# A change to a kernel

A Trainium2 kernel in raw Bass. Each change is traced through the code before it is run; then its result is given, and at the end why.

## The inputs

The reference program's inputs, by name, type and shape:

~~~text
x: float32 [1, 2048, 256]
ctx_1024: float32 [1, 1601, 256]
mask_1x1xSxS2_ff0: float32 [1, 1, 2048, 1601]
mask_BxS2_bk0: bool [1, 1601]
L0_attn_Wq: float32 [256, 256]
L0_attn_Wk: float32 [256, 256]
L0_attn_Wv: float32 [256, 256]
L0_attn_Wo: float32 [256, 256]
L0_attn_rel: float32 [16, 129]
L0_attn_ln_gamma: float32 [256]
L0_attn_ln_beta: float32 [256]
L0_xattn_wq: float32 [256, 256]
L0_xattn_bq: float32 [256]
L0_xattn_wk: float32 [256, 256]
L0_xattn_bk: float32 [256]
L0_xattn_wv: float32 [256, 256]
L0_xattn_bv: float32 [256]
L0_xattn_wo: float32 [256, 256]
L0_xattn_bo: float32 [256]
L0_ffn_w_gate: float32 [768, 256]
L0_ffn_w_up: float32 [768, 256]
L0_ffn_w_down: float32 [256, 768]
L1_attn_w_qkv: float32 [256, 768]
L1_attn_b_qkv: float32 [768]
L1_attn_w_out: float32 [256, 256]
L1_attn_b_out: float32 [256]
L1_xattn_Wq: float32 [256, 256]
L1_xattn_bq: float32 [256]
L1_xattn_Wkv: float32 [512, 256]
L1_xattn_bkv: float32 [512]
L1_xattn_qn_w: float32 [16]
L1_xattn_qn_b: float32 [16]
L1_xattn_kn_w: float32 [16]
L1_xattn_kn_b: float32 [16]
L1_xattn_Wo: float32 [256, 256]
L1_xattn_bo: float32 [256]
L1_ffn_Wg: float32 [256, 8]
L1_ffn_W1: float32 [8, 256, 1024]
L1_ffn_W2: float32 [8, 1024, 256]
~~~

## The kernel

This version passes the check below. Parts that the changes do not touch are left out, as marked.

~~~python
from contextlib import ExitStack
import concourse.bass as bass
from concourse import mybir
from concourse.alu_op_type import AluOpType as ALU
FP32 = mybir.dt.float32
BF16 = mybir.dt.bfloat16
INT32 = mybir.dt.int32
UINT8 = mybir.dt.uint8
ACT = mybir.ActivationFunctionType
AX = mybir.AxisListType
P = 128
T = 2048
D = 256
FT = D // P
NT = T // P
TC = 1601
CT = -(-TC // P)
H = 16
DH = D // H
BANK = 512
CHUNK = 1024
PARTS = 3
# ... lines 23 to 27 left out
def cols_of(n, size=BANK):
    return [(c, min(c + size, n)) for c in range(0, n, size)]
class Mem:
# ... lines 31 to 41 left out
    def sb(self, name, shape, dtype=FP32):
        return self.stack.enter_context(self.nc.sbuf_tensor(f"{self.tag}_{name}", shape, dtype))
    def ps(self, name, shape, dtype=FP32):
        return self.stack.enter_context(self.nc.psum_tensor(f"{self.tag}_{name}", shape, dtype))
    def sem(self, name):
        self.sems.append(self.nc.alloc_semaphore(f"{self.tag}_{name}"))
# ... lines 48 to 51 left out
        ps = [m.ps(f"ps{b}", [P, BANK]) for b in range(2)]
        turned = m.sem("turned")
# ... lines 54 to 75 left out
def project_split(nc, tag, jobs, v_job, scan=None):
    R = 4
    with ExitStack() as st:
        m = Mem(nc, st, tag)
        ps = [m.ps(f"ps{b}", [P, BANK]) for b in range(R)]
        pv = [m.ps(f"pv{b}", [P, BANK]) for b in range(2)]
        whole = [m.sb(f"whole{b}", [P, BANK]) for b in range(2)]
        rest = [m.sb(f"rest{b}", [P, BANK]) for b in range(R)]
        parts = [m.sb(f"parts{b}", [P, PARTS, BANK], BF16) for b in range(R)]
# ... lines 85 to 109 left out
        with nc.Block() as block:
# ... lines 111 to 125 left out
            def _(act):
# ... lines 127 to 131 left out
                for n, (j, f, lo, hi) in enumerate(work):
                    w = hi - lo
                    if j[0] is None:
                        src = j[1][:, f, lo:hi]
                    else:
                        act.wait_ge(done, n + 1)
                        src = ps[n % R][:, 0:w]
# ... lines 139 to 174 left out
            def _(pool):
                for n, (j, f, lo, hi) in enumerate(work):
                    w = hi - lo
                    pool.wait_ge(second, n + 1)
                    pool.tensor_tensor(parts[n % R][:, 2, 0:w], rest[n % R][:, 0:w],
                                       parts[n % R][:, 1, 0:w], ALU.subtract).then_inc(third, 1)
            @block.sync
            def _(sp):
                for n, (j, f, lo, hi) in enumerate(work):
                    sp.wait_ge(third, n + 1)
                    for t in range(PARTS):
                        at = PARTS - 1 - t if j[6] else t
                        sp.dma_start(j[5][f * P:(f + 1) * P, at, lo:hi],
                                     parts[n % R][:, t, 0:hi - lo]).then_inc(stored[n % R], 16)
# ... lines 189 to 195 stand in the diff
    rows_e = rows_m + PARTS
    loads = 8 + (mode == "rel")
    def rows_of(kt):
        return min(P, nk - kt * P)
# ... lines 200 to 255 stand in the diff
    for k in range(H):
        START.append(START[-1] + sum(map(is_slot, plan(k))))
# ... lines 258 to 263 stand in the diff
        k = h - 1 if isinstance(h, int) else 4
        slots = [e for e in plan(k) if is_slot(e)]
        return start_of(h - 1) + max(n for n, e in enumerate(slots) if e[:2] == ("unit", 1)) + 1
    def out_turned(h):
        k = h + 1 if isinstance(h, int) else 4
        slots = [e for e in plan(k) if is_slot(e)]
        return start_of(h + 1) + slots.index(("out", 1)) + 1
    with ExitStack() as st:
        m = Mem(nc, st, tag)
        q_exp = [m.sb(f"q_exp{b}", [P, T], BF16) for b in range(2)]
# ... lines 274 to 280 stand in the diff
        max_neg = m.sb("max_neg", [P, NT])
        max_rest = m.sb("max_rest", [P, NT])
        max_bf = m.sb("max_bf", [P, P], BF16)
        max_row = m.sb("max_row", [PARTS * NT, P], BF16)
# ... lines 285 to 292 stand in the diff
        max_in = [m.sem(f"max_in{b}") for b in range(2)]
        row_in = [m.sem(f"row_in{b}") for b in range(2)]
        consts = m.sem("consts")
        key_in = m.sem("key_in")
        v_set = m.sem("v_set")
        passed = m.sem("passed")
        v_tail = m.sem("v_tail")
        v_in = m.sem("v_in")
        scored = m.sem("scored")
        expd = m.sem("expd")
        pv_done = m.sem("pv_done")
        filled = m.sem("filled")
        emptied = m.sem("emptied")
        neg_done = m.sem("neg_done")
        cut = m.sem("cut")
# ... lines 308 to 314 stand in the diff
        def per_head(body):
            def program(eng, looped=H // 2 - 1):
                for h in (0, 1):
                    body(eng, h, 0, h)
                with eng.Fori(1, looped) as pair:
                    for b in range(2):
                        body(eng, 2 * pair + b, pair, b)
# ... lines 322 to 329 stand in the diff
                def operands(q, k, sem, h):
                    for dst, src, order in ((q, q_dram, (0, 1, 0)), (k, k_dram, (1, 2, 2))):
                        head = src[bass.ds(h * DH, DH), :, :]
                        sp.dma_start(dst[0:3 * DH, :], head.rearrange("d t n -> (d t) n")).then_inc(sem, 16)
                        for n, t in enumerate(order):
                            sp.dma_start(dst[(3 + n) * DH:(4 + n) * DH, :], head[:, t, :]).then_inc(sem, 16)
                def load_exp(h, b):
# ... lines 337 to 349 stand in the diff
                        sp.dma_start(q_exp[b][rows_m + t:rows_m + t + 1, :].rearrange("o (i q) -> o i q", i=NT),
                                     max_row[t * NT:(t + 1) * NT, :]).then_inc(row_in[b], 16)
                if mode == "row":
                    sp.wait_ge(consts, n_consts)
                    for k in k_max + k_exp:
                        sp.dma_start(k[PAIRS:PAIRS + 1, :], key_row).then_inc(key_in, 16)
# ... lines 356 to 360 left out
                def body(sp, h, pair, b):
# ... lines 362 to 365 left out
                    if k + 3 < H:
                        load_max(h + 3, 1 - b)
                per_head(body)(sp, H // 2 - 2)
            @block.tensor
            def _(pe):
# ... lines 371 to 479 stand in the diff
                        everything(False)
# ... lines 481 to 483 left out
                    everything(False)
# ... lines 485 to 508 stand in the diff
            @block.vector
            def _(dve):
                dve.memset(max_part[:, :, :], -3.0e38).then_inc(consts, 1)
                for k in k_exp:
                    dve.memset(k[PAIRS:rows_e, :], 1.0).then_inc(consts, 1)
# ... lines 514 to 527 stand in the diff
                        dve.tensor_reduce(max_neg[:, :], max_part[:, :, :], op=ALU.max, axis=AX.X,
                                          negate=True).then_inc(neg_done, 1)
                def keep_row(h, pair, b, slot, bank):
# ... lines 531 to 538 stand in the diff
                    dve.wait_ge(filled, slot + 1)
                    turned_o = bank[:, :].rearrange("q (i c) -> q i c", i=NT)
                    dve.reciprocal(denom[:, :], turned_o[:, :, DH]).then_inc(denoms, 1)
                    dve.wait_ge(denoms, h + 1)
                    dve.tensor_tensor(o_tok[:, :, bass.ds(h * DH, DH)], turned_o[:, :, 0:DH],
                                      denom[:, :].unsqueeze(2).broadcast_to([P, NT, DH]),
# ... lines 545 to 566 stand in the diff
                    pool.memset(v_head[b][:, :, :], 0.0).then_inc(v_set, 1)
                pool.wait_ge(v_set, 2)
                for b in range(2):
                    pool.memset(v_head[b][:, :, DH:DH + 1], 1.0).then_inc(v_set, 1)
# ... lines 571 to 577 stand in the diff
                        pool.tensor_copy(v_head[b][0:nk - full * P, full, 0:DH],
                                         v_sb[0:nk - full * P, full, bass.ds(h * DH, DH)]).then_inc(v_tail, 1)
                        pool.wait_ge(v_tail, h + 1)
                        pool.sem_inc(passed, 1)
                    pool.tensor_copy(v_head[b][:, 0:full, 0:DH],
                                     v_sb[:, 0:full, bass.ds(h * DH, DH)]).then_inc(v_in, 1)
                def split_max(h):
                    pool.wait_ge(neg_done, h + 1)
                    at_least(pool, row_sb, h)
                    pool.sem_inc(passed, 1)
                    pool.tensor_copy(max_bf[:, 0:NT], max_neg[:, :]).then_inc(cut, 1)
                    pool.wait_ge(cut, 4 * h + 1)
                    pool.tensor_tensor(max_rest[:, :], max_neg[:, :], max_bf[:, 0:NT],
                                       ALU.subtract).then_inc(cut, 1)
                    pool.wait_ge(cut, 4 * h + 2)
                    pool.sem_inc(passed, 1)
                    pool.tensor_copy(max_bf[:, NT:2 * NT], max_rest[:, :]).then_inc(cut, 1)
# ... lines 595 to 604 left out
def project_norm(nc, tag, x_tok, src_fm=None, w=None, bias=None, ones=None, resid=1.0, eps=LN_EPS,
                 out=None, addend=None):
    out = x_tok if out is None else out
    KF = 0 if src_fm is None else src_fm.shape[1]
    with ExitStack() as st:
        m = Mem(nc, st, tag)
        ps = [m.ps(f"ps{b}", [P, BANK]) for b in range(2)] if KF else None
# ... lines 612 to 624 left out
        with nc.Block() as block:
            if KF:
                @block.tensor
                def _(pe):
                    for t in range(NT):
                        if t >= 2:
                            pe.wait_ge(summed, t - 1)
                        for k in range(KF):
                            last = pe.matmul(ps[t % 2][:, 0:D], src_fm[:, k, t * P:(t + 1) * P], w[:, k, :],
                                             start=k == 0, stop=k == KF - 1 and bias is None)
                        if bias is not None:
                            last = pe.matmul(ps[t % 2][:, 0:D], ones[0:1, :], bias[0:1, :],
# ... lines 637 to 671 left out
        lin, cen, sq, dev, inv = ([m.sb(f"{n}{b}", [P, BANK]) for b in range(2)]
                                  for n in ("lin", "cen", "sq", "dev", "inv"))
# ... lines 674 to 754 left out
        ps = [m.ps(f"ps{b}", [P, BANK]) for b in range(2)]
        step = m.sem("step")
        turned = m.sem("turned")
# ... lines 758 to 803 left out
def quantised_ffn(nc, tag, x_tok, x_fm, wg, wu, gate, magic_cell):
    X, G, U, HID, O = range(5)
# ... lines 806 to 816 left out
        ps = [m.ps(f"ps{b}", [P, BANK]) for b in range(4)]
# ... lines 818 to 956 left out
E = 8
# ... lines 958 to 964 left out
        ps, cum, tot = (m.ps(n, [P, BANK])[:, 0:NT * E].rearrange("p (t e) -> p t e", t=NT)
                        for n in ("logits", "cum", "tot"))
# ... lines 967 to 980 left out
        row = m.sb("row", [P, NT])
# ... lines 982 to 984 left out
        expd = m.sem("expd")
        iotas = m.sem("iotas")
        step = m.sem("step")
# ... lines 988 to 1014 left out
                def then(ins):
                    n[0] += 1
                    ins.then_inc(step, 1)
                    dve.wait_ge(step, n[0])
# ... lines 1019 to 1052 left out
def experts(nc, tag, x_tok, slot, back, gate_keep, w1, w2, rows_dram, res_dram, zero_done, addend, ident):
    with ExitStack() as st:
# ... lines 1055 to 1067 left out
        turned, copied, made, gelued, outed, kept = (
            m.sem(n) for n in ("turned", "copied", "made", "gelued", "outed", "kept"))
        stored = [m.sem(f"stored{b}") for b in range(2)]
        fetched, weighed = m.sem("fetched"), m.sem("weighed")
        def at_least(eng, sem, value):
            if not (isinstance(value, int) and value <= 0):
                eng.wait_ge(sem, value)
# ... lines 1075 to 1082 left out
        with nc.Block() as block:
# ... lines 1084 to 1117 left out
            def _(pe):
                def body(pe, e, pair, b):
# ... lines 1120 to 1128 left out
                    for f in range(HET):
                        at_least(pe, gelued, e * HET + f - 3)
                        for k in range(FT):
                            last = pe.matmul(ph[f % 4][:, :], w1s[b][:, k, f * P:(f + 1) * P], xfm[b][:, k, :],
# ... lines 1133 to 1135 left out
                    for t in range(CAPT):
                        at_least(pe, kept, e * CAPT + t - 1)
                        for f in range(HET):
                            last = pe.matmul(pr[t][:, :], hid[b][:, f, t * P:(t + 1) * P], w2s[b][:, f, :],
# ... lines 1140 to 1167 left out
def load(nc, tag, pairs):
    with ExitStack() as st:
        done = Mem(nc, st, tag).sem("done")
        with nc.Block() as block:
            @block.sync
            def _(sp):
                for dst, src in pairs:
                    sp.dma_start(dst, src, allow_slow_non_contiguous=True).then_inc(done, 16)
                sp.wait_ge(done, 16 * len(pairs))
def begin_load(nc, triples):
    with nc.Block() as block:
        @block.sync
        def _(sp):
            for dst, src, sem in triples:
                sp.dma_start(dst, src, allow_slow_non_contiguous=True).then_inc(sem, 16)
# ... lines 1183 to 1190 left out
    return v.rearrange("(f p) -> p f", p=P)
def row_everywhere(v):
# ... lines 1193 to 1206 stand in the diff
            def _(sp):
# ... lines 1208 to 1215 stand in the diff
                def then(ins):
                    n[0] += 1
                    ins.then_inc(step, 1)
                    dve.wait_ge(step, n[0])
                dve.wait_ge(got, 32)
                then(dve.memset(lin[:, 0, 0:P - 1], NEG))
                then(dve.tensor_scalar(lin[:, 0, P - 1:2 * P - 1], r[:, 0, 0:MAXREL], r[:, 0, MAXREL:MAXREL + 1],
                                       None, ALU.subtract))
                then(dve.memset(lin[:, 0, 2 * P - 1:W], 0.0))
                then(dve.memset(lin[:, 1, 0:P], 0.0))
# ... lines 1226 to 1236 stand in the diff
    with ExitStack() as st:
        m = Mem(nc, st, tag)
        own, every = m.sb("own", [P, 1]), m.sb("every", [P, 1])
        reduced, spread, set_ = m.sem("reduced"), m.sem("spread"), m.sem("set")
        with nc.Block() as block:
            @block.vector
            def _(dve):
                dve.tensor_reduce(own[:, :], largest[:, :], op=ALU.max, axis=AX.X).then_inc(reduced, 1)
                dve.wait_ge(spread, 1)
                dve.tensor_scalar(flag[:, :], every[0:1, :], 0.0, None, ALU.is_gt).then_inc(set_, 1)
# ... lines 1247 to 1252 left out
        step = Mem(nc, st, tag).sem("step")
# ... lines 1254 to 1259 left out
def decoder(nc, a, out, stop=99, dump=None):
    Mem.retired.clear()
    with ExitStack() as top:
# ... lines 1263 to 1270 left out
        eye, neg_eye, group_mean = (c32[:, n, :] for n in range(3))
        eye_bf, flip = c16[:, 0, :], c16[:, 1, :]
        bands = c16[:, 2:4, :]
        before, ones_sq = c16[:, 4, :], c16[:, 5, :]
# ... lines 1275 to 1286 stand in the diff
            load(nc, "l0", [(x_tok[:, :, :], x_rows),
                            (c32[:, :, :], a["const32"].rearrange("c p n -> p c n")),
                            (wide16[:, :, :], a["const16"].rearrange("c p n -> p c n"))])
            prepare(nc, "p1", [lambda d: d.tensor_copy(c16[:, :, :], wide16[:, :, :])])
        prepare(nc, "p0", [lambda d: d.memset(ones[:, :], 1.0),
# ... lines 1292 to 1298 stand in the diff
                m = Mem(nc, st, tag)
                fm = m.sb("fm", [P, FT, T])
# ... lines 1301 to 1317 left out
        with ExitStack() as st:
            m = Mem(nc, st, "a0")
            v_sb = m.sb("v_sb", [P, NT, D])
            with ExitStack() as inner:
# ... lines 1322 to 1326 left out
                load(nc, "a0l", [(w[n][:, :, :], in_major(a[name])) for n, name in
                                 enumerate(("L0_attn_WqT", "L0_attn_WkT", "L0_attn_WvT"))]
# ... lines 1329 to 1331 left out
                to_feature_major(nc, "a0t", o_tok, fm, eye, gamma, beta)
# ... lines 1333 to 1339 stand in the diff
            mask_in = [m.sem(f"mask_in{n}") for n in range(4)]
            mask_rows = a["mask_1x1xSxS2_ff0"][0, 0].rearrange("(t p) n -> p t n", p=P)
            v_sb = m.sb("v_sb", [P, CT, D])
            flag = m.sb("flag", [1, 1], INT32)
            largest = m.sb("largest", [P, NT])
            with ExitStack() as inner:
# ... lines 1346 to 1363 left out
                project_split(nc, "x0s", [(w[0], fm, T, 0.25, cols[0], q_dram, False),
                                          (w[1], ctx, TC, 1.0, cols[1], kx_dram, True)], (w[2], ctx, TC, vb, v_sb),
# ... lines 1366 to 1372 stand in the diff
            gate = m.sb("gate", [P, F0T, T])
# ... lines 1374 to 1393 left out
        with ExitStack() as st:
# ... lines 1395 to 1410 left out
            attention(nc, "a1a", T, "tri", q_dram, k_dram, v_sb, o_tok, eye, flip=flip, bands=bands,
                      ident_bf=eye_bf)
        with ExitStack() as st:
            m = Mem(nc, st, "x1")
            v_sb = m.sb("v_sb", [P, CT, D])
            key_row = m.sb("key_row", [1, TC], BF16)
# ... lines 1417 to 1450 left out
            slot, back = m.sb("slot", [P, NT], mybir.dt.uint32), m.sb("back", [P, NT], mybir.dt.uint32)
# ... lines 1452 to 1511 left out
~~~

## The check

Each version is built for the chip and then run in the instruction-level simulator with its race detector on. The run must end, and the outputs must be finite and agree with the reference within bounds. A version can fail by a data race, a semaphore race, a deadlock, NaN or inf, wrong values, a read of memory that it has not written, or a refusal by the build. The simulator fills memory that was never written with NaN and refuses most reads of bytes that still belong to an earlier tile. The race detector takes semaphore waits and drains, with what follows from them, as order. Queue order serves between TensorE's matmuls and transposes, except in the row-tile case below; on another engine it does not order a compute instruction's write after an earlier compute instruction's read, whatever the distance. It also counts as data races, when nothing orders them, two engines on one PSUM bank and 32-partition quadrant, reads included; two matmuls from different row tiles of one tiling mode into one bank and quadrant; and two Pool instructions in which different Q7 cores both read or both write the same 16 partitions, the cores being counted from each operand's start partition. A wait on an engine's compute instruction covers its earlier compute instructions. Most reads of SBUF or PSUM bytes last written under another tensor's name are refused, padding included.

## Change 1, to the kernel above

~~~diff
--- before.py
+++ after.py
@@ -189,7 +189,8 @@
                 for b in range(R):
                     sp.wait_ge(stored[b], 16 * PARTS * len(work[b::R]))
 def attention(nc, tag, nk, mode, q_dram, k_dram, v_sb, o_tok, ident, flip=None, bands=None,
-              band_dram=None, key_row=None, mask_sb=None, mask_flag=None, neg_eye=None, ident_bf=None):
+              band_dram=None, band_rows=None, key_row=None, mask_sb=None, mask_flag=None, neg_eye=None,
+              ident_bf=None, group=2):
     causal = mode in ("rel", "tri")
     KT = -(-nk // P)
     rows_m = PAIRS + (mode == "row")
@@ -200,56 +201,66 @@
     def first_q(kt):
         return kt * P if causal else 0
     def chunks(kt):
-        return [(max(lo, first_q(kt)), hi) for lo, hi in cols_of(T, CHUNK) if hi > first_q(kt)]
+        return [(max(lo, first_q(kt)), hi) for lo, hi in cols_of(T) if hi > first_q(kt)]
     STEPS = [(kt, c) for kt in range(KT) for c in chunks(kt)]
     NC = len(STEPS)
     FIRST_OF = [min(n for n, s in enumerate(STEPS) if s[0] == kt) for kt in range(KT)] + [NC]
-    UNITS = [(i, c, lo, hi) for i in range(NT)
-             for c, (lo, hi) in enumerate(cols_of((i + 1) * P if causal else nk))]
+    GROUPS = [list(range(kt, min(kt + group, KT))) for kt in range(0, KT, group)]
+    NG = len(GROUPS)
+    def key_pieces(i):
+        n = (i + 1) * P
+        return [(max(hi - BANK, 0), hi) for hi in range(n, 0, -BANK)]
+    UNITS = []
+    if causal:
+        UNITS = [("keys", i, c, lo, hi) for i in range(NT) for c, (lo, hi) in enumerate(key_pieces(i))]
+    else:
+        whole, rest = nk // BANK, nk % BANK
+        at_once = BANK // rest
+        for i0 in range(0, NT, at_once):
+            tiles = range(i0, min(i0 + at_once, NT))
+            UNITS += [("keys", i, c, c * BANK, (c + 1) * BANK) for i in tiles for c in range(whole)]
+            UNITS.append(("rest", tiles, whole, whole * BANK, nk))
     NU = len(UNITS)
-    SWITCH = 5 if causal else 9
+    SWITCH = 4 if causal else 8
     TURN = SWITCH + 2
-    weight = [T - first_q(kt) for kt in range(KT)]
-    split = NU - int(round(NU * sum(weight[:SWITCH]) / sum(weight)))
+    width = [hi - lo for _, (lo, hi) in STEPS]
+    late_steps, early_steps = range(FIRST_OF[SWITCH]), range(FIRST_OF[SWITCH], NC)
+    split = NU - int(round(NU * sum(width[n] for n in late_steps) / sum(width)))
     def shared_out(units, steps):
-        total, given, at, out = sum(weight[s] for s in steps), 0, 0, {}
-        for s in steps:
-            given += weight[s]
+        total, given, at, out = sum(width[n] for n in steps), 0, 0, {}
+        for n in steps:
+            given += width[n]
             end = round(len(units) * given / total)
-            out[s] = units[at:end]
+            out[n] = units[at:end]
             at = end
         return out
-    LATE = shared_out(list(range(split, NU)), range(SWITCH))
-    EARLY = shared_out(list(range(split)), range(SWITCH, KT))
+    LATE = shared_out(list(range(split, NU)), late_steps)
+    EARLY = shared_out(list(range(split)), early_steps)
     def plan(k):
         events = []
-        for kt in range(KT):
-            todo = []
-            if kt < SWITCH and k + 1 < H:
-                todo = [("unit", 1, u) for u in LATE[kt]]
-            if kt >= SWITCH and k + 2 < H:
-                todo = [("unit", 2, u) for u in EARLY[kt]]
-            def some(turns_left):
-                n = -(-len(todo) // turns_left)
-                events.extend(todo[:n])
-                del todo[:n]
-            chunks_here = range(FIRST_OF[kt], FIRST_OF[kt + 1])
-            for n in chunks_here:
+        for g, kts in enumerate(GROUPS):
+            steps = range(FIRST_OF[kts[0]], FIRST_OF[kts[-1] + 1])
+            for n in steps:
                 events.append(("score", n))
-                some(chunks_here[-1] - n + 2)
-            if kt > 0:
-                events.append(("v", 0, kt - 1))
-            elif k > 0:
-                events.append(("v", 1, KT - 1))
-            some(1)
-            if kt == 2 and k > 0:
+                if n in LATE and k + 1 < H:
+                    events += [("unit", 1, u) for u in LATE[n]]
+                if n in EARLY and k + 2 < H:
+                    events += [("unit", 2, u) for u in EARLY[n]]
+                if n == steps[len(steps) // 2]:
+                    if g > 0:
+                        events.append(("v", 0, g - 1))
+                    elif k > 0:
+                        events.append(("v", 1, NG - 1))
+            if 2 in kts and k > 0:
                 events.append(("out", 1))
-            if kt == TURN and k + 1 < H:
+            if TURN in kts and k + 1 < H:
                 events.append(("max", 1))
         return events
-    RING = 3
+    RING = 5
+    BANKS = 2
     PER_HEAD = NU + 2
-    assert PER_HEAD % RING == 0 and NC % 2 == 0
+    PAD = -2 * PER_HEAD % RING
+    assert 2 * NC % BANKS == 0
     def is_slot(event):
         return event[0] in ("unit", "out", "max")
     START = [NU + split + 1]
@@ -258,6 +269,11 @@
     assert all(START[k] == START[1] + (k - 1) * PER_HEAD for k in range(1, H - 1))
     def start_of(h):
         return START[h] if isinstance(h, int) else (h - 1) * PER_HEAD + START[1]
+    def bank_of(n, k):
+        return (n + PAD * (k // 2)) % RING
+    def freed_by(n, k):
+        first = START[k // 2 * 2] if k > 1 else 0
+        return n - RING + 1 if n - first >= RING or k < 2 else min(n - RING + 1 + PAD, first)
     def maxima_end(h):
         if isinstance(h, int) and h == 0:
             return NU
@@ -274,7 +290,7 @@
         k_exp = [m.sb(f"k_exp{b}", [P, nk], BF16) for b in range(2)]
         q_max = [m.sb(f"q_max{b}", [P, T], BF16) for b in range(2)]
         k_max = [m.sb(f"k_max{b}", [P, nk], BF16) for b in range(2)]
-        probs = [m.sb(f"probs{b}", [P, T]) for b in range(2)]
+        probs = [[m.sb(f"probs{b}_{n}", [P, T]) for n in range(group)] for b in range(2)]
         v_head = [m.sb(f"v_head{b}", [P, KT, 32]) for b in range(2)]
         o_sb = m.sb("o_sb", [P, BANK])
         max_part = m.sb("max_part", [P, NT, 4])
@@ -285,8 +301,10 @@
         denom = m.sb("denom", [P, NT])
         if mode == "rel":
             band_e = [m.sb(f"band_e{b}", [P, PARTS, 2 * P], BF16) for b in range(2)]
-            band_m = [m.sb(f"band_m{b}", [P, PARTS, 2 * P], BF16) for b in range(2)]
-        scores = [m.ps(f"scores{b}", [P, CHUNK]) for b in range(2)]
+        if causal:
+            band_m = [m.sb(f"band_m{b}", [P, BANK]) for b in range(2 if mode == "rel" else 1)]
+            summed_sb = m.sb("summed_sb", [P, BANK])
+        scores = [m.ps(f"scores{b}", [P, BANK]) for b in range(BANKS)]
         ring = [m.ps(f"ring{b}", [P, BANK]) for b in range(RING)]
         o_ps = m.ps("o_ps", [P, BANK])
         head_in = [m.sem(f"head_in{b}") for b in range(2)]
@@ -308,7 +326,7 @@
         row_sb = m.sem("row_sb")
         o_kept = m.sem("o_kept")
         denoms = m.sem("denoms")
-        n_consts = 3 + 4 * (mode == "row")
+        n_consts = 3 + 4 * (mode == "row") + 2 * (mode == "rel") + 2 * (mode == "tri")
         def at_least(eng, sem, value):
             if not (isinstance(value, int) and value <= 0):
                 eng.wait_ge(sem, value)
@@ -322,8 +340,8 @@
                 for h in range(2 * looped, H):
                     body(eng, h, h // 2, h % 2)
             return program
-        def known(h):
-            return h if isinstance(h, int) else 4
+        def known(h, b=0):
+            return h if isinstance(h, int) else 4 + b
         with nc.Block() as block:
             @block.sync
             def _(sp):
@@ -337,13 +355,15 @@
                     at_least(sp, scored, (h - 1) * NC)
                     operands(q_exp[b], k_exp[b], head_in[b], h)
                     if mode == "rel":
-                        sp.dma_start(band_e[b][:, :, :], band_dram(h, 0)).then_inc(head_in[b], 16)
+                        sp.dma_start(band_e[b][:, :, :], band_dram(h)).then_inc(head_in[b], 16)
                 def load_max(h, b):
                     if known(h) >= 2:
                         sp.wait_ge(filled, maxima_end(h - 2))
                     operands(q_max[b], k_max[b], max_in[b], h)
                     if mode == "rel":
-                        sp.dma_start(band_m[b][:, :, :], band_dram(h, 1)).then_inc(max_in[b], 16)
+                        if known(h) >= 2:
+                            sp.wait_ge(neg_done, h - 1)
+                        sp.dma_start(band_m[b][:, 2 * P:4 * P], band_rows(h)).then_inc(max_in[b], 16)
                 def load_row(h, b):
                     sp.wait_ge(row_sb, h + 1)
                     for t in range(PARTS):
@@ -371,109 +391,112 @@
                 pe.wait_ge(consts, n_consts)
                 if mode == "row":
                     pe.wait_ge(key_in, 64)
-                def unit(u, slot, bank, b, nth, general):
-                    i, c, lo, hi = UNITS[u]
+                def queries(q, i):
+                    if not causal:
+                        return q[0:rows_m, i * P:(i + 1) * P]
+                    forward = q[0:rows_m, i * P:(i + 1) * P]
+                    return bass.AP(forward.tensor, forward.offset + P - 1, [forward.ap[0], [-1, P]])
+                def unit(u, slot, free, bank, b, nth, general):
+                    kind, at, c, lo, hi = UNITS[u]
                     if u == 0:
                         pe.wait_ge(max_in[b], 16 * loads * (nth + 1))
-                    at_least(pe, emptied, slot - RING + 1)
-                    adds = []
-                    if mode == "rel":
-                        for x in (i - 1, i):
-                            if x >= 0 and lo <= x * P < hi:
-                                for t in range(PARTS):
-                                    adds.append((bank[:, x * P - lo:(x + 1) * P - lo], flip[:, :],
-                                                 band_m[b][:, t, (x - i + 1) * P:(x - i + 2) * P]))
-                    if mode == "tri" and hi == (i + 1) * P:
-                        adds.append((bank[:, i * P - lo:(i + 1) * P - lo], flip[:, :], bands[:, 1, :]))
-                    if general:
-                        adds.append((bank[:, 0:hi - lo], neg_eye[:, :], mask_sb[:, i, lo:hi]))
-                    last = pe.matmul(bank[:, 0:hi - lo], q_max[b][0:rows_m, i * P:(i + 1) * P],
-                                     k_max[b][0:rows_m, lo:hi], start=True, stop=True)
-                    for out, lhs, rhs in adds:
-                        last = pe.matmul(out, lhs, rhs, start=False, stop=True, skip_group_check=True)
+                    at_least(pe, emptied, free)
+                    w = hi - lo
+                    for n, i in enumerate([at] if kind == "keys" else at):
+                        last = pe.matmul(bank[:, n * w:(n + 1) * w], queries(q_max[b], i),
+                                         k_max[b][0:rows_m, lo:hi], start=True, stop=True, skip_group_check=True)
+                        if general:
+                            last = pe.matmul(bank[:, n * w:(n + 1) * w], neg_eye[:, :], mask_sb[:, i, lo:hi],
+                                             start=False, stop=True, skip_group_check=True)
                     last.then_inc(filled, 1)
                 def score(kt, n, h, b, general):
                     lo, hi = STEPS[n][1]
-                    bank = scores[n % 2]
-                    base = lo // CHUNK * CHUNK
+                    bank = scores[(b * NC + n) % BANKS]
+                    base = lo // BANK * BANK
                     rows = rows_of(kt)
-                    at_least(pe, expd, h * NC + n - 1)
-                    pieces = [(max(lo, s), min(hi, s + BANK)) for s in range(base, base + CHUNK, BANK)
-                              if min(hi, s + BANK) > max(lo, s)]
-                    for s, e in pieces:
-                        adds = []
-                        if mode == "rel":
-                            for x in (kt, kt + 1):
-                                if s <= x * P < e:
-                                    for t in range(PARTS):
-                                        adds.append((x * P, flip[:, :], band_e[b][:, t, (x - kt) * P:(x - kt + 1) * P]))
-                        if mode == "tri" and s == kt * P:
-                            adds.append((s, flip[:, :], bands[:, 0, :]))
-                        if general:
-                            for x in range(s // P, e // P):
-                                adds.append((x * P, mask_sb[:, x, kt * P:kt * P + rows], neg_eye[:, :]))
-                        last = pe.matmul(bank[0:rows, s - base:e - base],
-                                         k_exp[b][0:rows_e, kt * P:kt * P + rows],
-                                         q_exp[b][0:rows_e, s:e], start=True, stop=True)
-                        for a, (x, lhs, rhs) in enumerate(adds):
-                            last = pe.matmul(bank[0:rows, x - base:x - base + P], lhs, rhs, start=False,
+                    at_least(pe, expd, h * NC + n - BANKS + 1)
+                    last = pe.matmul(bank[0:rows, lo - base:hi - base], k_exp[b][0:rows_e, kt * P:kt * P + rows],
+                                     q_exp[b][0:rows_e, lo:hi], start=True, stop=True)
+                    if mode == "rel":
+                        end = min((kt + 2) * P, T)
+                        if lo < end:
+                            x0, x1 = max(lo, kt * P), min(hi, end)
+                            for t in range(PARTS):
+                                last = pe.matmul(bank[0:rows, x0 - base:x1 - base], flip[:, :],
+                                                 band_e[b][:, t, x0 - kt * P:x1 - kt * P], start=False,
+                                                 stop=True, skip_group_check=True)
+                    if mode == "tri" and lo == kt * P:
+                        last = pe.matmul(bank[0:rows, lo - base:lo - base + P], flip[:, :], bands[:, 0, :],
+                                         start=False, stop=True, skip_group_check=True)
+                    if general:
+                        for x in range(lo // P, hi // P):
+                            last = pe.matmul(bank[0:rows, x * P - base:(x + 1) * P - base],
+                                             mask_sb[:, x, kt * P:kt * P + rows], neg_eye[:, :], start=False,
                                              stop=True, skip_group_check=True)
                     last.then_inc(scored, 1)
-                def times_v(kt, h, b):
-                    rows = rows_of(kt)
-                    pe.wait_ge(expd, h * NC + FIRST_OF[kt + 1])
-                    if kt == 0:
+                def times_v(g, h, b):
+                    kts = GROUPS[g]
+                    pe.wait_ge(expd, h * NC + FIRST_OF[kts[-1] + 1])
+                    if g == 0:
                         pe.wait_ge(v_in, h + 1)
                         at_least(pe, o_kept, h)
-                    i0 = kt if causal else 0
-                    tile = probs[(b * KT + kt) % 2]
-                    for j in range(4):
-                        c0 = -(-(i0 - j) // 4) if i0 > j else 0
-                        if c0 >= 4:
-                            continue
-                        last_kt = max(k for k in range(KT) if not causal or k <= 12 + j)
-                        src = tile[0:rows, :].rearrange("k (c j q) -> k c j q", c=4, j=4)[:, c0:4, j, :]
-                        mm = pe.matmul(o_ps[32 * j:32 * j + 32, c0 * P:BANK], v_head[b][0:rows, kt, :], src,
-                                       start=kt == 0, stop=kt == last_kt, tile_position=(0, 32 * j))
+                    for kt in kts:
+                        rows = rows_of(kt)
+                        i0 = kt if causal else 0
+                        tile = probs[(b * NG + g) % 2][kt - kts[0]]
+                        for j in range(4):
+                            c0 = -(-(i0 - j) // 4) if i0 > j else 0
+                            if c0 >= 4:
+                                continue
+                            last_kt = max(k for k in range(KT) if not causal or k <= 12 + j)
+                            src = tile[0:rows, :].rearrange("k (c j q) -> k c j q", c=4, j=4)[:, c0:4, j, :]
+                            mm = pe.matmul(o_ps[32 * j:32 * j + 32, c0 * P:BANK], v_head[b][0:rows, kt, :], src,
+                                           start=kt == 0, stop=kt == last_kt, tile_position=(0, 32 * j))
                     mm.then_inc(pv_done, 1)
-                def turn_max(h, slot, bank):
+                def turn_max(h, free, bank):
                     pe.wait_ge(cut, 4 * (h + 1))
-                    at_least(pe, emptied, slot - RING + 1)
-                    pe.transpose(bank[:, 0:P // 2].bitcast(BF16), max_bf[:, :],
-                                 ident_bf[:, :]).then_inc(filled, 1)
-                def turn_out(h, slot, bank):
+                    at_least(pe, emptied, free)
+                    if causal:
+                        pe.matmul(bank[:, 0:P], max_bf[:, :], flip[:, :], start=True, stop=True).then_inc(filled, 1)
+                    else:
+                        pe.transpose(bank[:, 0:P // 2].bitcast(BF16), max_bf[:, :],
+                                     ident_bf[:, :]).then_inc(filled, 1)
+                def turn_out(h, free, bank):
                     pe.wait_ge(o_kept, h + 1)
-                    at_least(pe, emptied, slot - RING + 1)
+                    at_least(pe, emptied, free)
                     for c in range(4):
                         last = pe.transpose(bank[:, c * P:(c + 1) * P], o_sb[:, c * P:(c + 1) * P], ident[:, :])
                     last.then_inc(filled, 1)
                 def everything(general):
                     for slot in range(NU + split):
                         u, g = (slot, 0) if slot < NU else (slot - NU, 1)
-                        unit(u, slot, ring[slot % RING], g, 0, general)
-                    turn_max(0, NU + split, ring[(NU + split) % RING])
+                        unit(u, slot, freed_by(slot, 0), ring[bank_of(slot, 0)], g, 0, general)
+                    turn_max(0, freed_by(NU + split, 0), ring[bank_of(NU + split, 0)])
                     def steps(_, h, pair, b):
+                        k = known(h, b)
                         pe.wait_ge(head_in[b], 16 * loads * (pair + 1))
                         pe.wait_ge(row_in[b], 16 * PARTS * (pair + 1))
-                        slot, place = start_of(h), START[known(h)]
-                        for event in plan(known(h)):
+                        ahead_of = start_of(h) - START[k]
+                        n = START[k]
+                        for event in plan(k):
                             if event[0] == "score":
                                 score(STEPS[event[1]][0], event[1], h, b, general)
                             elif event[0] == "v":
                                 times_v(event[2], h - event[1], (b + event[1]) % 2)
                             else:
-                                bank = ring[place % RING]
+                                bank, free = ring[bank_of(n, k)], freed_by(n, k)
+                                free = free + ahead_of if not isinstance(h, int) else free
                                 if event[0] == "unit":
                                     ahead = event[1]
-                                    unit(event[2], slot, bank, (b + ahead) % 2, pair + (b + ahead) // 2, general)
+                                    unit(event[2], n, free, bank, (b + ahead) % 2, pair + (b + ahead) // 2, general)
                                 elif event[0] == "out":
-                                    turn_out(h - 1, slot, bank)
+                                    turn_out(h - 1, free, bank)
                                 else:
-                                    turn_max(h + 1, slot, bank)
-                                slot, place = slot + 1, place + 1
+                                    turn_max(h + 1, free, bank)
+                                n += 1
                     per_head(steps)(pe)
-                    times_v(KT - 1, H - 1, 1)
-                    turn_out(H - 1, START[H], ring[START[H] % RING])
+                    times_v(NG - 1, H - 1, 1)
+                    turn_out(H - 1, freed_by(START[H], H - 1), ring[bank_of(START[H], H - 1)])
                 if mode == "mask":
                     flag = pe.value_load(mask_flag, min_val=0, max_val=1)
                     with pe.If(flag == 0):
@@ -485,24 +508,25 @@
             @block.scalar
             def _(act):
                 def keep_out(h):
-                    act.wait_ge(pv_done, (h + 1) * KT)
+                    act.wait_ge(pv_done, (h + 1) * NG)
                     if known(h) > 0:
                         act.wait_ge(filled, out_turned(h - 1))
                     act.activation(o_sb[:, :], o_ps[:, :], ACT.Copy).then_inc(o_kept, 1)
                 def body(act, h, pair, b):
-                    k = known(h)
-                    for kt in range(KT):
-                        rows = rows_of(kt)
-                        for n in range(FIRST_OF[kt], FIRST_OF[kt + 1]):
-                            lo, hi = STEPS[n][1]
-                            base = lo // CHUNK * CHUNK
-                            act.wait_ge(scored, h * NC + n + 1)
-                            if n == FIRST_OF[kt]:
-                                at_least(act, pv_done, h * KT + kt - 1)
-                            act.activation(probs[(b * KT + kt) % 2][0:rows, lo:hi],
-                                           scores[n % 2][0:rows, lo - base:hi - base],
-                                           ACT.Exp).then_inc(expd, 1)
-                        if kt == 0 and k > 0:
+                    k = known(h, b)
+                    for g, kts in enumerate(GROUPS):
+                        for kt in kts:
+                            rows = rows_of(kt)
+                            for n in range(FIRST_OF[kt], FIRST_OF[kt + 1]):
+                                lo, hi = STEPS[n][1]
+                                base = lo // BANK * BANK
+                                act.wait_ge(scored, h * NC + n + 1)
+                                if n == FIRST_OF[kts[0]]:
+                                    at_least(act, pv_done, h * NG + g - 1)
+                                act.activation(probs[(b * NG + g) % 2][kt - kts[0]][0:rows, lo:hi],
+                                               scores[(b * NC + n) % BANKS][0:rows, lo - base:hi - base],
+                                               ACT.Exp).then_inc(expd, 1)
+                        if g == 0 and k > 0:
                             keep_out(h - 1)
                 per_head(body)(act)
                 keep_out(H - 1)
@@ -514,14 +538,31 @@
                 if mode == "row":
                     for q in q_exp + q_max:
                         dve.memset(q[PAIRS:PAIRS + 1, :], 1.0).then_inc(consts, 1)
+                if mode == "rel":
+                    for band in band_m:
+                        dve.memset(band[:, 0:2 * P], 0.0).then_inc(consts, 1)
+                if mode == "tri":
+                    dve.memset(band_m[0][:, 0:3 * P], 0.0).then_inc(consts, 1)
+                    dve.tensor_copy(band_m[0][:, 3 * P:4 * P], bands[:, 1, :]).then_inc(consts, 1)
                 dve.wait_ge(consts, n_consts)
-                def take(u, h, slot, bank):
-                    i, c, lo, hi = UNITS[u]
+                def take(u, h, b, slot, bank):
+                    kind, at, c, lo, hi = UNITS[u]
+                    w = hi - lo
                     if u == 0:
                         at_least(dve, neg_done, h)
                     dve.wait_ge(filled, slot + 1)
-                    dve.tensor_reduce(max_part[:, i, c:c + 1], bank[:, 0:hi - lo], op=ALU.max,
-                                      axis=AX.X).then_inc(emptied, 1)
+                    if kind == "rest":
+                        tiles = bank[:, 0:len(at) * w].rearrange("q (i k) -> q i k", k=w)
+                        dve.tensor_reduce(max_part[:, at[0]:at[-1] + 1, c], tiles, op=ALU.max,
+                                          axis=AX.X).then_inc(emptied, 1)
+                    elif causal and hi == (at + 1) * P:
+                        band = band_m[b if mode == "rel" else 0]
+                        dve.tensor_tensor_reduce(summed_sb[:, 0:w], bank[:, 0:w], band[:, BANK - w:BANK], 1.0,
+                                                 -3.0e38, ALU.add, ALU.max,
+                                                 max_part[:, at, c:c + 1]).then_inc(emptied, 1)
+                    else:
+                        dve.tensor_reduce(max_part[:, at, c:c + 1], bank[:, 0:w], op=ALU.max,
+                                          axis=AX.X).then_inc(emptied, 1)
                     if u == NU - 1:
                         dve.wait_ge(emptied, slot + 1)
                         at_least(dve, cut, 4 * h)
@@ -531,8 +572,8 @@
                     dve.wait_ge(filled, slot + 1)
                     if pair is not None:
                         dve.wait_ge(row_in[b], 16 * PARTS * (pair + 1))
-                    dve.tensor_copy(max_row[:, :], bank[0:PARTS * NT, 0:P // 2].bitcast(BF16))\
-                        .then_inc(row_sb, 1)
+                    turned = bank[0:PARTS * NT, 0:P] if causal else bank[0:PARTS * NT, 0:P // 2].bitcast(BF16)
+                    dve.tensor_copy(max_row[:, :], turned).then_inc(row_sb, 1)
                     dve.wait_ge(row_sb, h + 1)
                     dve.sem_inc(emptied, 1)
                 def normalise(h, slot, bank):
@@ -545,22 +586,23 @@
                                       ALU.mult).then_inc(emptied, 1)
                 for slot in range(NU + split):
                     u, g = (slot, 0) if slot < NU else (slot - NU, 1)
-                    take(u, g, slot, ring[slot % RING])
-                keep_row(0, None, 0, NU + split, ring[(NU + split) % RING])
+                    take(u, g, g, slot, ring[bank_of(slot, 0)])
+                keep_row(0, None, 0, NU + split, ring[bank_of(NU + split, 0)])
                 def body(dve, h, pair, b):
-                    slot, place = start_of(h), START[known(h)]
-                    for event in filter(is_slot, plan(known(h))):
-                        bank = ring[place % RING]
+                    k = known(h, b)
+                    slot, n = start_of(h), START[k]
+                    for event in filter(is_slot, plan(k)):
+                        bank = ring[bank_of(n, k)]
                         if event[0] == "unit":
-                            take(event[2], h + event[1], slot, bank)
+                            take(event[2], h + event[1], (b + event[1]) % 2, slot, bank)
                         elif event[0] == "out":
                             normalise(h - 1, slot, bank)
                         else:
                             keep_row(h + 1, pair, b, slot, bank)
-                        slot, place = slot + 1, place + 1
+                        slot, n = slot + 1, n + 1
                 per_head(body)(dve)
                 dve.wait_ge(emptied, START[H])
-                normalise(H - 1, START[H], ring[START[H] % RING])
+                normalise(H - 1, START[H], ring[bank_of(START[H], H - 1)])
             @block.gpsimd
             def _(pool):
                 for b in range(2):
@@ -571,7 +613,7 @@
                 pool.memset(max_bf[:, :], 0.0).then_inc(v_set, 1)
                 pool.wait_ge(v_set, 5)
                 def copy_v(h, b):
-                    at_least(pool, pv_done, (h - 1) * KT)
+                    at_least(pool, pv_done, (h - 1) * NG)
                     pool.sem_inc(passed, 1)
                     full = nk // P
                     if full < KT:
@@ -1193,14 +1235,14 @@
     return v.unsqueeze(0).broadcast_to([P, v.shape[0]])
 def by_head(v):
     return bass.AP(v.tensor, 0, [[0, P // DH], [1, DH], [1, 1]])
-def build_bands(nc, tag, rel, rel_back, band_dram):
+def build_bands(nc, tag, rel, rel_back, band_dram, band_line):
     W = 3 * P
     with ExitStack() as st:
         m = Mem(nc, st, tag)
         r = m.sb("r", [H, 2, MAXREL + 1])
         lin = m.sb("lin", [H, 2, W])
         rest = m.sb("rest", [H, 2, W])
-        parts = m.sb("parts", [H, 2, PARTS, W], BF16)
+        parts = m.sb("parts", [H, PARTS, W], BF16)
         got, step, out = m.sem("got"), m.sem("step"), m.sem("out")
         with nc.Block() as block:
             @block.sync
@@ -1208,8 +1250,9 @@
                 sp.dma_start(r[:, 0, :], rel).then_inc(got, 16)
                 sp.dma_start(r[:, 1, :], rel_back).then_inc(got, 16)
                 sp.wait_ge(step, 12)
-                sp.dma_start(band_dram, parts[:, :, :, :]).then_inc(out, 16)
-                sp.wait_ge(out, 16)
+                sp.dma_start(band_dram, parts[:, :, :]).then_inc(out, 16)
+                sp.dma_start(band_line, lin[:, 1, :]).then_inc(out, 16)
+                sp.wait_ge(out, 32)
             @block.vector
             def _(dve):
                 n = [0]
@@ -1226,11 +1269,11 @@
                 then(dve.tensor_scalar(lin[:, 1, P:2 * P], r[:, 1, 1:MAXREL + 1], r[:, 1, 0:1], None,
                                        ALU.subtract))
                 then(dve.memset(lin[:, 1, 2 * P:W], NEG))
-                then(dve.tensor_copy(parts[:, :, 0, :], lin[:, :, :]))
-                then(dve.tensor_tensor(rest[:, :, :], lin[:, :, :], parts[:, :, 0, :], ALU.subtract))
-                then(dve.tensor_copy(parts[:, :, 1, :], rest[:, :, :]))
-                then(dve.tensor_tensor(lin[:, :, :], rest[:, :, :], parts[:, :, 1, :], ALU.subtract))
-                then(dve.tensor_copy(parts[:, :, 2, :], lin[:, :, :]))
+                then(dve.tensor_copy(parts[:, 0, :], lin[:, 0, :]))
+                then(dve.tensor_tensor(rest[:, 0, :], lin[:, 0, :], parts[:, 0, :], ALU.subtract))
+                then(dve.tensor_copy(parts[:, 1, :], rest[:, 0, :]))
+                then(dve.tensor_tensor(rest[:, 1, :], rest[:, 0, :], parts[:, 1, :], ALU.subtract))
+                then(dve.tensor_copy(parts[:, 2, :], rest[:, 1, :]))
                 then(dve.memset(rest[:, 0, 0:1], 0.0))
 def mask_state(nc, tag, largest, flag):
     RMAX = bass.bass_isa.ReduceOp.max
@@ -1275,12 +1318,16 @@
         q_dram = nc.dram_tensor("q_parts", [D, PARTS, T], BF16).ap()
         k_dram = nc.dram_tensor("k_parts", [D, PARTS, T], BF16).ap()
         kx_dram = nc.dram_tensor("kx_parts", [D, PARTS, TC], BF16).ap()
-        band_dram = nc.dram_tensor("bands", [H, 2, PARTS, 3 * P], BF16).ap()
+        band_dram = nc.dram_tensor("bands", [H, PARTS, 3 * P], BF16).ap()
+        band_line = nc.dram_tensor("band_lines", [H, 3 * P], FP32).ap()
         rows_dram = nc.dram_tensor("expert_rows", [2 * T, D], FP32).ap()
         res_dram = nc.dram_tensor("expert_results", [T, D], FP32).ap()
-        def band_of(h, which):
-            line = band_dram[bass.ds(h, 1), which, :, 0:2 * P]
+        def band_of(h):
+            line = band_dram[bass.ds(h, 1), :, 0:2 * P]
             return bass.AP(band_dram.tensor, line.offset, [[1, P], [3 * P, PARTS], [1, 2 * P]])
+        def band_rows_of(h):
+            line = band_line[bass.ds(h, 1), 0:2 * P]
+            return bass.AP(band_line.tensor, line.offset, [[1, P], [1, 2 * P]])
         x_rows = a["x"][0].rearrange("(t p) d -> p t d", p=P)
         with ExitStack() as st:
             wide16 = Mem(nc, st, "l0w").sb("wide16", [P, len(CONST16), P])
@@ -1292,7 +1339,7 @@
                            lambda d: d.memset(cells[:, 0:2], 0.0),
                            lambda d: d.memset(cells[:, 2:3], MAGIC),
                            lambda d: d.memset(cells[:, 3:4], QN_EPS)])
-        build_bands(nc, "bands", a["L0_attn_rel"], a["rel_back"], band_dram)
+        build_bands(nc, "bands", a["L0_attn_rel"], a["rel_back"], band_dram, band_line)
         fm_spare = o_tok[:, :, :].rearrange("p t d -> p (t d)").rearrange("p (f n) -> p f n", f=FT)
         def close(tag, w_dram, b_dram, resid, after_load=None):
             with ExitStack() as st:
@@ -1333,7 +1380,7 @@
                 project_split(nc, "a0s", [(w[0], fm, T, 0.25, zero_col, q_dram, False),
                                           (w[1], fm, T, 1.0, zero_col, k_dram, True)], (w[2], fm, T, vb, v_sb))
             attention(nc, "a0a", T, "rel", q_dram, k_dram, v_sb, o_tok, eye, flip=flip, band_dram=band_of,
-                      ident_bf=eye_bf)
+                      band_rows=band_rows_of, ident_bf=eye_bf)
         with ExitStack() as st:
             m = Mem(nc, st, "x0")
             mask_sb = m.sb("mask", [P, NT, TC])
@@ -1366,7 +1413,7 @@
                               scan=(mask_sb, mask_in, largest))
                 mask_state(nc, "x0f", largest, flag)
             attention(nc, "x0a", TC, "mask", q_dram, kx_dram, v_sb, o_tok, eye, mask_sb=mask_sb,
-                      mask_flag=flag[0:1, 0:1], neg_eye=neg_eye, ident_bf=eye_bf)
+                      mask_flag=flag[0:1, 0:1], neg_eye=neg_eye, ident_bf=eye_bf, group=1)
         with ExitStack() as st:
             m = Mem(nc, st, "f0")
             wd = m.sb("wd", [P, F0T, D])
~~~

### Trace

1. Hunks in order.
- Signature: `band_rows` and `group=2`.
- Planning: 512-column `chunks`, `GROUPS`, new `UNITS`, `SWITCH` 4/8, `shared_out` by step, `plan`, `RING = 5`, `BANKS = 2`, `PAD`.
- `bank_of` and `freed_by`: ring bank and `emptied` target.
- Buffers: `probs` `group` deep, `band_m` fp32 [P, 512], new `summed_sb`, `scores` one bank each.
- `n_consts` and `known(h, b)`.
- SP: `band_dram(h)`, `band_rows(h)`, new wait on `neg_done`.
- PE: reversed queries, `unit`, `score`, `times_v`, `turn_max`.
- ACT: groups in `pv_done`.
- DVE: band constants, `take` with `tensor_tensor_reduce`, `keep_row`.
- Pool: `(h - 1) * NG`.
- `build_bands`, `band_line`, `band_rows_of`, and the calls.

2. Space. PSUM is 2 scores + 5 ring + 1 `o_ps` = 8 banks, exactly full. SBUF `probs` grows by 16 KiB per partition where group is 2. The call holding the 102,464-byte mask passes `group=1`, so its `probs` do not grow. The full SBUF total cannot be formed from the printed lines. No excess is shown.

3. Causal steps: `chunks` gives 4, 3, 2, 1 per block of four kt, so NC = 40. Non-causal NC = 52. `score` uses `(b * NC + n) % 2` and waits `expd >= h*NC + n - 1`, which covers step n-2, the same bank's last reader. ACT uses the same index. Closed by that wait.

4. Causal units: 4·(1+2+3+4) = 40, PER_HEAD 42, PAD = -84 % 5 = 1. At the first slot F of a pair the shift adds 1, so slot F follows slot F-4 in its bank. `freed_by` returns min(F-3, F) = F-3, which covers slot F-4. Slot F+4 follows F-5, and the function asks for F, which is stronger. Slot F+5 asks for F+1, covering F. In the loop, 84 + 1 per pair is a multiple of 5, so the banks fixed for k = 4, 5 repeat.

5. Non-causal units: 48 whole and rests of 7, 7 and 2 tiles of 65 columns, so NU = 51, PER_HEAD 53, PAD = 4. Slot F takes the bank of F-1. The function returns min(F, F) = F, so F-1 must be emptied. The last turn uses k = 15 with a slot far beyond START[14]. DVE uses the same `bank_of`. The ring holds.

6. Can grouped V products deadlock? Causal NG = 8. At the middle of group g PE runs V of g-1 after `expd` for that group. ACT starts group g+1 after `pv_done >= h*NG + g`, met by that product. At group 0 the old head's last product sits at the middle. ACT finishes its group-0 exps, then `keep_out(h-1)` waits for it. V of group 0 comes in group 1 and needs `o_kept >= h`. No cycle. Row mode has NG = 7, mask 13; two heads give 14 and 26, so tile parity repeats.

7. `turn_max` comes after kts [6, 7] in causal mode. Late units end before kt 4, so `neg_done` and `cut` for head h+1 can finish. `out` sits in group 1 after ACT's `keep_out`. Both waits can be met.

8. Reversed queries: row p of the bank is query 127-p. The old add was flip times band, giving band[127-q]; now row p needs band[p] unflipped. `band_rows_of` reads line[p + x], at most 127 + 255 = 382 of 384. The diagonal piece is c = 0, of width min(512, n), and `band[:, BANK-w:BANK]` aligns its last 256 columns with tiles i-1 and i. For i = 0 it takes only the last 128. `turn_max` multiplies by flip, restoring the order. Values agree.

9. `build_bands`: six building steps, five splitting steps and the final memset make 12, as SP waits. `lin[:, 1, :]` is no longer overwritten, since the remainder goes to `rest[:, 1, :]`. `out` reaches 32. Closed.

10. Is `band_m` refilled while DVE reads it? The load for h waits `neg_done >= h - 1`, so head h-2's reductions are finished. DVE's reads follow `filled`, which PE raises after its `max_in` wait at unit 0. The zero columns 0:256 are disjoint from the DMA, and consts total 3 + 2. In tri mode the memset 0:384 and copy 384:512 are disjoint, again 2.

11. Rest bank: seven `start=True` matmuls in one bank. The Trainium skill's PSUM page says the start clears bits, not data. Each tile's mask add follows its own start before the next one, so no sum is lost. Reduction shape [P, 7, 65] to `max_part[:, 0:7, 3]` fits.

12. New output `summed_sb`: one buffer, written by every diagonal unit:
`dve.tensor_tensor_reduce(summed_sb[:, 0:w], bank[:, 0:w], band[:, BANK - w:BANK], ...).then_inc(emptied, 1)`.
Slots 0, 1, 2 and 3 are i = 0 to 3, each one diagonal piece, with w = 128, 256, 384 and 512. All four write `summed_sb[:, 0:128]`. Does a wait order slot 1's write after slot 0's? Slot 1 waits `filled >= 2`. PE raises that after `at_least(pe, emptied, freed_by(1, 0))`, whose value is 1-5+1 = -3, so no wait is emitted. `neg_done` is waited only at u = 0, and with value 0 it is not emitted. Nothing on that path has seen `emptied >= 1`.

13. Could later slots be ordered? A slot s learns through PE only that `emptied >= s - 4`, which covers slot s-5. Diagonal units stand 1 to 4 slots apart in the causal list (i = 4 and 5 two apart, i = 12 and 13 four apart). All fall inside that window, so the overlap recurs in every head. `dve.wait_ge(emptied, slot + 1)` appears only after the last unit.

14. Does DVE queue order serve? The check counts waits and drains as order and grants queue order only to TensorE. Its explicit statement for other engines names a write after a read, so write after write is less plainly ruled. The Trainium skill's VectorE page says the drain between ops is no data-visibility fence; it does not say two writes are ordered for a checker. The printed code waits between Pool's overlapping `memset` calls on `v_head` (`pool.wait_ge(v_set, 2)`). The suspicion stands. `summed_sb` is never read, so values would not suffer.

15. Operand legality: `tensor_tensor_reduce` has one PSUM and one SBUF input, which VectorE permits. The query step of -1 lies in the free dimension. PE reads bf16 `max_bf` and `flip` together into fp32 PSUM.

16. Forecast: ring, groups, bands and loads close. The riskiest point is the repeated write of `summed_sb` at slots 0 and 1 of the first causal attention, with no semaphore path between them on any schedule. A data race is the likeliest first failure; a pass remains possible if in-order writes of one engine are accepted.

Verdict before the run: it fails with a data race (chance of passing: 50 in 100).

### Result

The version was refused by the build.

~~~text
AssertionError: matmul: the stationary operand (lhsT) lowers to [[2048, 96], [-1, 128]], whose free dimension has a negative step; the compiler back end reads the stationary operand back to front, so lhsT cannot be reversed (the compiler back end: "RHS AP cannot have negative stride")
  line 389, in attention: @block.tensor
  line 507, in _: everything(False)
  line 473, in everything: unit(u, slot, freed_by(slot, 0), ring[bank_of(slot, 0)], g, 0, general)
  line 406, in unit: last = pe.matmul(bank[:, n * w:(n + 1) * w], queries(q_max[b], i),
~~~

## Trying a fix

The build refuses the `lhsT` of the matmul in `unit`: 96 rows of pitch 2048, read as 128 columns at step -1. `queries` sets this off, since in causal modes it returns `[-1, P]`, and `unit` passes that as stationary operand at slot 0. Step 15 wrongly let it through. A repair must take queries forwards, so row p is query p and everything paired with the reversal must follow. The rel band needs `line[127 - p + x]`: with 128 copies at pitch 384, a source step of 383 reads it with positive steps. The tri band needs `flip` applied once, through `o_ps`, before `consts` completes. `turn_max` needs the identity. Reversing the DMA of `q_max` instead would move single 2-byte elements. No other printed stationary operand has a negative step.

~~~diff
--- before.py
+++ after.py
@@ -327,4 +327,5 @@
         o_kept = m.sem("o_kept")
         denoms = m.sem("denoms")
+        band_set = m.sem("band_set")
         n_consts = 3 + 4 * (mode == "row") + 2 * (mode == "rel") + 2 * (mode == "tri")
         def at_least(eng, sem, value):
@@ -389,12 +390,9 @@
             @block.tensor
             def _(pe):
+                if mode == "tri":
+                    pe.matmul(o_ps[:, 0:P], flip[:, :], bands[:, 1, :], start=True, stop=True).then_inc(band_set, 1)
                 pe.wait_ge(consts, n_consts)
                 if mode == "row":
                     pe.wait_ge(key_in, 64)
-                def queries(q, i):
-                    if not causal:
-                        return q[0:rows_m, i * P:(i + 1) * P]
-                    forward = q[0:rows_m, i * P:(i + 1) * P]
-                    return bass.AP(forward.tensor, forward.offset + P - 1, [forward.ap[0], [-1, P]])
                 def unit(u, slot, free, bank, b, nth, general):
                     kind, at, c, lo, hi = UNITS[u]
@@ -404,5 +402,5 @@
                     w = hi - lo
                     for n, i in enumerate([at] if kind == "keys" else at):
-                        last = pe.matmul(bank[:, n * w:(n + 1) * w], queries(q_max[b], i),
+                        last = pe.matmul(bank[:, n * w:(n + 1) * w], q_max[b][0:rows_m, i * P:(i + 1) * P],
                                          k_max[b][0:rows_m, lo:hi], start=True, stop=True, skip_group_check=True)
                         if general:
@@ -458,5 +456,6 @@
                     at_least(pe, emptied, free)
                     if causal:
-                        pe.matmul(bank[:, 0:P], max_bf[:, :], flip[:, :], start=True, stop=True).then_inc(filled, 1)
+                        pe.matmul(bank[:, 0:P], max_bf[:, :], ident_bf[:, :], start=True,
+                                  stop=True).then_inc(filled, 1)
                     else:
                         pe.transpose(bank[:, 0:P // 2].bitcast(BF16), max_bf[:, :],
@@ -544,5 +543,6 @@
                 if mode == "tri":
                     dve.memset(band_m[0][:, 0:3 * P], 0.0).then_inc(consts, 1)
-                    dve.tensor_copy(band_m[0][:, 3 * P:4 * P], bands[:, 1, :]).then_inc(consts, 1)
+                    dve.wait_ge(band_set, 1)
+                    dve.tensor_copy(band_m[0][:, 3 * P:4 * P], o_ps[:, 0:P]).then_inc(consts, 1)
                 dve.wait_ge(consts, n_consts)
                 def take(u, h, b, slot, bank):
@@ -1252,5 +1252,5 @@
                 sp.wait_ge(step, 12)
                 sp.dma_start(band_dram, parts[:, :, :]).then_inc(out, 16)
-                sp.dma_start(band_line, lin[:, 1, :]).then_inc(out, 16)
+                sp.dma_start(band_line, lin[:, 1, :].unsqueeze(1).broadcast_to([H, P, W])).then_inc(out, 16)
                 sp.wait_ge(out, 32)
             @block.vector
@@ -1320,5 +1320,5 @@
         kx_dram = nc.dram_tensor("kx_parts", [D, PARTS, TC], BF16).ap()
         band_dram = nc.dram_tensor("bands", [H, PARTS, 3 * P], BF16).ap()
-        band_line = nc.dram_tensor("band_lines", [H, 3 * P], FP32).ap()
+        band_line = nc.dram_tensor("band_lines", [H, P, 3 * P], FP32).ap()
         rows_dram = nc.dram_tensor("expert_rows", [2 * T, D], FP32).ap()
         res_dram = nc.dram_tensor("expert_results", [T, D], FP32).ap()
@@ -1327,6 +1327,6 @@
             return bass.AP(band_dram.tensor, line.offset, [[1, P], [3 * P, PARTS], [1, 2 * P]])
         def band_rows_of(h):
-            line = band_line[bass.ds(h, 1), 0:2 * P]
-            return bass.AP(band_line.tensor, line.offset, [[1, P], [1, 2 * P]])
+            line = band_line[bass.ds(h, 1), 0, P - 1:3 * P - 1]
+            return bass.AP(band_line.tensor, line.offset, [[3 * P - 1, P], [1, 2 * P]])
         x_rows = a["x"][0].rearrange("(t p) d -> p t d", p=P)
         with ExitStack() as st:
~~~

The stationary operand now has step 1, and both bands and the turn agree with forward queries. Row 127 of the rel band ends at 127 * 383 + 382 = 49023, inside 49152. `consts` keeps its totals, and its wait orders DVE's read of `o_ps` before later products. The broadcast DMA source is a new form. The repeated writes of `summed_sb`, left as they are, may show as a race; queue order for writes seems somewhat likelier to serve. Chance of passing: 60 in 100.

The patched version failed with a data race.

~~~text
RaceCondition: Single-core race (core 0)
WRITE(a0a_summed_sb) without proper synchronization with prior op WRITE(a0a_summed_sb) which is DVE instruction #106, but this WRITE is only synchronized with DVE instructions through #105.
Prior Instruction I-3988 : DVE TENSOR_TENSOR_REDUCE_ADD_MAX wait:S[a0a_filled]>=1 out=[dt.float32@a0a_summed_sb_set:[[512, 128], [1, 128]], dt.float32@a0a_max_part_set:[[64, 128], [1, 1]]] in=[dt.float32@a0a_ring0_set:[[512, 128], [1, 128]], dt.float32@a0a_band_m0_set+384:[[512, 128], [1, 128]], -300000000000000000000000000000000000000, 1] isa_opcode=174 verify=True op_name=TENSOR_TENSOR_REDUCE_ADD_MAX rd1_en=True subdim=0 shape=CustomDveShape.TTSS imm2=0.0 row=1 perf_max=0 stateful=False 
[cut]
~~~

### A second try, on top of the first

The first fault is gone: the build accepts the kernel and the simulator runs. What shows now is the race that steps 12 and 13 suspected. DVE instruction #106 is the first `tensor_tensor_reduce` on `a0a_summed_sb`, after `a0a_filled` >= 1, reading `ring0`: slot 0. The later write is synchronized with DVE only through #105; its own line is cut. It is likely slot 1, whose `filled` wait brings no `emptied` count, as `freed_by(1, 0)` is -3. DVE queue order does not serve for this write after a write. Later diagonal units stand one to four slots apart, inside the five-bank ring's window. A repair needs a wait, before each such write, on all earlier slots: `emptied` at `slot`, one increment per slot.

~~~diff
--- before.py
+++ after.py
@@ -558,4 +558,5 @@
                     elif causal and hi == (at + 1) * P:
                         band = band_m[b if mode == "rel" else 0]
+                        at_least(dve, emptied, slot)
                         dve.tensor_tensor_reduce(summed_sb[:, 0:w], bank[:, 0:w], band[:, BANK - w:BANK], 1.0,
                                                  -3.0e38, ALU.add, ALU.max,
~~~

Before slot `slot`, DVE has issued exactly `slot` increments of `emptied`, so the wait can be met and needs every earlier slot finished; that orders all earlier writes of `summed_sb`. Every increment it does not count comes after it in DVE's program. No buffer or semaphore is added. Left open are the broadcast `band_line` store, the values of both bands, and races in the later modes, which the early stop hid. Chance of passing: 77 in 100.

The patched version passed the check.

The run confirms both patches together within the check; it was not run on a chip, and the hunks of the first patch were not tested apart. The refusal and the race are cured. The wait adds order: "on all earlier slots" is more than needed, as the previous diagonal unit's count suffices. Nothing reads `summed_sb`, so no output depended on the order of its writes; the wait answers the detector's race and mends no value. "one to four slots apart": five where `("out", 1)` separates i = 15 from i = 0, already ordered through `neg_done`.

## Why change 1 failed

The message gives the deciding rule: a stationary operand's free dimension may not step backwards. The column steps from -1,023 to 1,024 on the Trainium skill's TensorE page are a condition for fast weight load, not a licence for this build. Before the change `unit` took the query slice forwards and reversed only the band, through `flip`.

The second rule came from the run: two DVE writes to the same bytes need an order between them, from a wait, a drain or what follows from these. Before the change the units of one head shared no output bytes, since each reduction wrote its own `max_part` column.

On a chip. The build refuses this version, so no program exists and nothing reaches a chip.

The trace in hindsight. Step 15 went wrong. It closed the reversed query with "The query step of -1 lies in the free dimension", as if that made a negative step legal on either matmul operand. It did not ask which operand `queries(q_max[b], i)` is; the argument order of `pe.matmul` shows it. Step 8 checked what the reversal computes, not whether the build accepts it. Step 16 and the verdict therefore put a data race first, where the build refused the version before any run.

Steps 12 to 14 named the race on the single `summed_sb`, and the first try's run bore it out once the refusal was gone. Step 14 had left open whether queue order serves for two writes of one engine; the run settled that it does not for DVE. At the first slots of a pair `freed_by` asks for more than step 13's `s - 4`, for example F-3 at slot F, so step 13's "only" is too narrow there.

To carry over. When a change feeds a matmul an access pattern with a negative step, settle whether it is the stationary operand, because the build refuses a reversed free dimension there; and where an engine other than TensorE rewrites the same bytes, see that a wait, a drain or what follows from these orders the writes, even if nothing reads them.
